# A change to a kernel

A Trainium2 kernel in Tile. Each change is traced through the code before it is run; then its result is given, and at the end why.

## The inputs

From the reference program:

~~~python
kernel_name = 'mk_gnn_ffn_d4_gnn_r16_22e692'
~~~

The reference program's inputs, by name, type and shape:

~~~text
x: float32 [3125, 256]
src: int32 [50000]
dst: int32 [50000]
edge_attr_256: float32 [50000, 256]
L0_gnn_W: float32 [256, 8, 32]
L0_gnn_att_src: float32 [8, 32]
L0_gnn_att_dst: float32 [8, 32]
L0_gnn_bias: float32 [256]
L0_ffn_gate_w: float32 [256, 16]
L0_ffn_gate_b: float32 [16]
L0_ffn_w1: float32 [16, 256, 512]
L0_ffn_b1: float32 [16, 512]
L0_ffn_w2: float32 [16, 512, 256]
L0_ffn_b2: float32 [16, 256]
L0_ffn_gamma: float32 [256]
L0_ffn_beta: float32 [256]
L1_gnn_W: float32 [8, 256, 32]
L1_gnn_a_src: float32 [8, 32]
L1_gnn_a_dst: float32 [8, 32]
L1_ffn_Wr: float32 [256, 8]
L1_ffn_br: float32 [8]
L1_ffn_W1: float32 [8, 256, 512]
L1_ffn_b1: float32 [8, 512]
L1_ffn_W2: float32 [8, 512, 256]
L1_ffn_b2: float32 [8, 256]
L1_ffn_gamma: float32 [256]
L1_ffn_beta: float32 [256]
L2_gnn_W1: float32 [256, 8, 32]
L2_gnn_a_src1: float32 [8, 32]
L2_gnn_a_dst1: float32 [8, 32]
L2_gnn_b1: float32 [256]
L2_gnn_W2: float32 [256, 1, 256]
L2_gnn_a_src2: float32 [1, 256]
L2_gnn_a_dst2: float32 [1, 256]
L2_gnn_b2: float32 [256]
L2_ffn_W_gat: float32 [256, 16]
L2_ffn_att_src: float32 [4, 4]
L2_ffn_att_dst: float32 [4, 4]
L2_ffn_b_gat: float32 [16]
L2_ffn_ln_gamma: float32 [16]
L2_ffn_ln_beta: float32 [16]
L2_ffn_W1: float32 [4, 256, 512]
L2_ffn_b1: float32 [4, 512]
L2_ffn_W2: float32 [4, 512, 256]
L2_ffn_b2: float32 [4, 256]
L2_ffn_edge_index: int32 [2, 65536]
L3_gnn_Wq: float32 [256, 256]
L3_gnn_bq: float32 [256]
L3_gnn_Wk: float32 [256, 256]
L3_gnn_bk: float32 [256]
L3_gnn_Wv: float32 [256, 256]
L3_gnn_bv: float32 [256]
L3_gnn_We: float32 [256, 256]
L3_gnn_Ws: float32 [256, 256]
L3_gnn_bs: float32 [256]
L3_ffn_Wr: float32 [256, 8]
L3_ffn_br: float32 [8]
L3_ffn_W1: float32 [8, 256, 256]
L3_ffn_b1: float32 [8, 256]
L3_ffn_g1: float32 [8, 256]
L3_ffn_be1: float32 [8, 256]
L3_ffn_m1: float32 [8, 256]
L3_ffn_v1: float32 [8, 256]
L3_ffn_W2: float32 [8, 256, 256]
L3_ffn_b2: float32 [8, 256]
L3_ffn_g2: float32 [8, 256]
L3_ffn_be2: float32 [8, 256]
L3_ffn_m2: float32 [8, 256]
L3_ffn_v2: float32 [8, 256]
L3_ffn_Wo: float32 [8, 256, 256]
L3_ffn_bo: float32 [8, 256]
~~~

## The kernel

This version passes the check below. Parts that the changes do not touch are left out, as marked.

~~~python
import math
from contextlib import ExitStack
import concourse.bass as bass
import concourse.tile as tile
from concourse import mybir
from concourse.masks import make_identity
from concourse._compat import with_exitstack
F32 = mybir.dt.float32
BF16 = mybir.dt.bfloat16
I32 = mybir.dt.int32
U32 = mybir.dt.uint32
AF = mybir.ActivationFunctionType
ALU = mybir.AluOpType
AX = mybir.AxisListType
PSUM = bass.MemoryType.PSUM
DRAM = bass.MemoryType.DRAM
P = 128
C = 256
KC = C // P
N = 3125
NT = 25
NP = NT * P
BIG = 1e30
G = 4
GW = 8
GB = 64
GV = 4
NB = 5
KH = 32
HB = 3
HN = 3
SLOTS = [5, 6, 7, 8, 8, 9, 9, 10, 10, 11, 11, 12, 13, 13, 14, 15, 16, 17, 18, 20, 23, 27, 31, 26, 5]
BINS = 2 * KH + 1
BLOCKS = [(b * 512, min(512, NP - b * 512)) for b in range((NP + 511) // 512)]
def pool_of(tc, **kw):
    return tc.tile_pool(reuse_waits="tile", **kw)
# ... lines 37 to 43 left out
class Kernel:
# ... lines 45 to 47 left out
        self.const = ctx.enter_context(pool_of(tc, name="const", bufs=1))
        self.dram = ctx.enter_context(pool_of(tc, name="dram", bufs=1, space=DRAM))
        c = self.const
        self.ident = c.tile([P, P], F32, name="ident")
# ... lines 52 to 54 left out
        self.row = c.tile([P, P], F32, name="row")
        nc.gpsimd.iota(self.row, pattern=[[1, P]], base=0, channel_multiplier=0, allow_small_or_imprecise_dtypes=True)
        self.part = c.tile([P, 1], F32, name="part")
        nc.gpsimd.iota(self.part, pattern=[[0, 1]], base=0, channel_multiplier=1, allow_small_or_imprecise_dtypes=True)
        self.node = c.tile([P, NT], F32, name="node")
        nc.gpsimd.iota(self.node, pattern=[[P, NT]], base=0, channel_multiplier=1, allow_small_or_imprecise_dtypes=True)
        self.before = c.tile([P, P], F32, name="before")
        nc.vector.tensor_scalar(self.before, self.row, self.part, None, op0=ALU.is_lt)
        self.after = c.tile([P, P], F32, name="after")
        nc.vector.tensor_scalar(self.after, self.row, self.part, None, op0=ALU.is_gt)
# ... lines 65 to 72 left out
        self.xs = c.tile([P, NT, C], F32, name="xs")
# ... lines 74 to 79 left out
        src = bass.AP(tensor=ap.tensor, offset=ap.offset, ap=[[0, P], [1, width]])
# ... lines 81 to 87 left out
        with pool_of(tc, name=name + "_l", bufs=1) as lp, pool_of(tc, name=name + "_p", bufs=1, space=PSUM) as pp:
# ... lines 89 to 96 left out
    def stats(self, pool, src, t0, n, name):
        nc = self.nc
        mv = pool.tile([P, n, 2], F32, name=name + "_mv", bufs=NT // n)
# ... lines 100 to 103 left out
        rs = pool.tile([P, n], F32, name=name + "_rs", bufs=NT // n)
# ... lines 105 to 107 left out
    def norm(self, pool, z):
        for t0 in range(0, NT, NB):
            mv, rs = self.stats(pool, self.xs, t0, NB, "ln")
# ... lines 111 to 113 left out
    def transposed(self, psum, z, zT, then=None):
# ... lines 115 to 125 left out
    def scatter(self, table, idx, in_, group):
        i = self.nc.gpsimd.indirect_dma_start(
            out=table, out_offset=bass.IndirectOffsetOnAxis(ap=idx, axis=0), in_=in_, in_offset=None)
        self.tc.declare_no_dep(i.ins, group=group, reason="every edge or node has a row of its own")
        self.tc.add_to_no_dep_group(group, i.ins)
        return i
    def edges_by_destination(self, name, src_ap, dst_ap, E, zc):
        nc, tc = self.nc, self.tc
        L = Edges()
        T = L.T = (E + P - 1) // P
# ... lines 136 to 143 stand in the diff
        with pool_of(tc, name="s0", bufs=1) as sp:
            L.tab = sp.tile([P, T, 3], I32, name="tab")
            dst = sp.tile([P, T], I32, name="dst")
            src = sp.tile([P, T], I32, name="src")
            if rest:
                nc.vector.memset(dst[96:, :], NP - 1)
                nc.vector.memset(src[96:, :], 0)
# ... lines 151 to 165 left out
            with pool_of(tc, name="sp0", bufs=1, space=PSUM) as pp:
# ... lines 167 to 176 left out
                L.wrong = self.const.tile([1, 1], I32, name="wrong")
                nc.vector.tensor_copy(L.wrong, total)
            r = nc.values_load(L.wrong[0:1, 0:1], min_val=0, max_val=P)
# ... lines 180 to 186 stand in the diff
            L.all = self.dram.tile([P, T, 3], I32, name=name + "_all")
            nc.sync.dma_start(out=L.all, in_=L.tab)
            with pool_of(tc, name="bp", bufs=1, space=PSUM) as pp:
                for _ in self.bounds(L, sp, pp, table, dstf):
# ... lines 191 to 196 left out
    def counting_sort(self, L, src, dst, dstf):
        nc, tc = self.nc, self.tc
        T, Ep, name = L.T, L.Ep, L.name
        table = self.dram.tile([Ep, 3], I32, name=name + "_table")
        with pool_of(tc, name="s1", bufs=1) as sp, pool_of(tc, name="s2", bufs=2) as wp:
# ... lines 202 to 233 left out
                po = pp.tile([32, 1], F32, name="po")
# ... lines 235 to 247 left out
                    hp = pp.tile([32, G, P], F32, name="hp", bufs=1)
# ... lines 249 to 292 left out
        def exchange(src, dst, h, flip, in_psum=False):
# ... lines 294 to 331 left out
    def sort_packed(self, name, src_ap, dst_ap, E, zc):
        nc, tc = self.nc, self.tc
        L = Edges()
        T = L.T = E // P
        L.Ep = E
        L.name, L.zc, L.group, L.heads = name, zc, GB, 4
        self.edge_tiles(L)
        with ExitStack() as scope:
# ... lines 340 to 357 left out
            L.table = self.dram.tile([P, T], F32, name=name + "_dst")
            nc.sync.dma_start(out=L.table, in_=dstf)
            L.sources = self.dram.tile([P, T], I32, name=name + "_src")
            nc.sync.dma_start(out=L.sources, in_=ij[:, 0, :])
        return L
    def sorted_bounds(self, L, sp, pp):
        dstf = sp.tile([P, L.T], F32, name="dstf3")
        self.nc.sync.dma_start(out=dstf, in_=L.table)
        yield from self.bounds(L, sp, pp, L.table, dstf)
# ... lines 367 to 374 stand in the diff
        nc.vector.memset(dnext, -5.0)
        nc.sync.dma_start(out=dnext[: P - 1, :], in_=L.table[1:, 0:1])
        self.marks(L, sp, dstf, dnext)
    def bounds(self, L, sp, pp, table, dstf):
        nc, tc, T, Ep = self.nc, self.tc, L.T, L.Ep
        heads = pp.tile([P, P], F32, name="heads")
        nc.tensor.transpose(heads, dstf[:, 0:1].to_broadcast([P, P]), self.ident)
# ... lines 382 to 388 left out
        at = sp.tile([P, NT], I32, name="at")
# ... lines 390 to 407 left out
        nc.vector.tensor_scalar(nxt, self.row, 1.0, self.part, op0=ALU.add, op1=ALU.is_equal)
# ... lines 409 to 422 left out
        nc.vector.scalar_tensor_tensor(dump, self.node, float(Ep), first, op0=ALU.add, op1=ALU.subtract)
# ... lines 424 to 438 left out
        nc, const, T, zc, name = self.nc, self.const, L.T, L.zc, L.name
        L.first = const.tile([P, NT], I32, name=name + "_first")
        L.end = const.tile([P, NT], I32, name=name + "_end")
        L.dst0 = const.tile([P, 1], I32, name=name + "_dst0")
        L.Z = self.dram.tile([L.Ep + NP, zc], F32, name=name + "_Z")
# ... lines 444 to 447 left out
    def mark_tiles(self, L, pool):
        T, name = L.T, L.name
        L.keep = pool.tile([P, T], F32, name=name + "_keep")
        L.cont = pool.tile([P, 1], F32, name=name + "_cont")
        NG = (T + L.group - 1) // L.group
        L.penG = pool.tile([P, NG * L.heads * (L.group + 1) + 1], F32, name=name + "_penG")
        L.CM = pool.tile([P, P], F32, name=name + "_CM")
        L.fix = pool.tile([P, 1], I32, name=name + "_fix")
        L.penL = pool.tile([8, P + 1], F32, name=name + "_penL")
    def chain_marks(self, L, sp, dstf):
        nc, tc, T = self.nc, self.tc, L.T
        GW, GH = L.group, L.heads
# ... lines 460 to 469 left out
        with pool_of(tc, name="cmp", bufs=1, space=PSUM) as pp:
# ... lines 471 to 487 left out
        nc, tc, T = self.nc, self.tc, L.T
# ... lines 489 to 497 left out
        S = self.S = Rows()
        const = self.const
        NR = HB + NT
        S.src = const.tile([P, S.total], I32, name="r_src")
        S.pen = const.tile([P, S.total], F32, name="r_pen")
        S.at = const.tile([P, len(S.groups)], I32, name="r_at")
        S.id = const.tile([P, NT], I32, name="r_id")
        S.to = const.tile([P, HN, HB * P], F32, name="r_to")
        S.of = const.tile([P, HB, HN, P], F32, name="r_of")
        S.head = const.tile([P, HB], F32, name="r_head")
        S.many = const.tile([P, HN], F32, name="r_many")
        S.penH = const.tile([8, HB * P + 1], F32, name="r_penH")
        S.bad = const.tile([1, 1], I32, name="r_bad")
# ... lines 511 to 520 left out
        nc.vector.tensor_scalar(real, self.node, float(N), None, op0=ALU.is_lt)
        data = new([P, NT, 3], "r_data")
# ... lines 523 to 537 left out
        after, ones = new([P, P], "r_after", BF16), new([P, P], "r_ones", BF16)
# ... lines 539 to 569 left out
        at = keep.rearrange("p b t -> p (b t)").rearrange("p (t b) -> p t b", b=BINS)
# ... lines 571 to 576 left out
        table = self.dram.tile([NP, 3], F32, name="r_table")
# ... lines 578 to 586 left out
        fb = NT - HN
        nh = n[:, fb:]
        nc.vector.tensor_scalar(S.many, nh, 0.0, None, op0=ALU.is_gt)
# ... lines 590 to 592 left out
        ps = pp.tile([P, 2, HN], F32, name="r_small", bufs=1)
# ... lines 594 to 613 left out
        of = pp.tile([P, HB, 3], F32, name="r_small", bufs=1)
# ... lines 615 to 617 left out
        row = new([P, HB, 3], "r_row")
# ... lines 619 to 628 left out
        nc.vector.tensor_scalar(S.head, part, 0.0, None, op0=ALU.is_equal)
# ... lines 630 to 663 left out
        ps = pp.tile([1, 1], F32, name="r_small", bufs=1)
# ... lines 665 to 687 left out
        nc, tc, T = self.nc, self.tc, L.T
        table = self.dram.tile([NP, L.zc], F32, name=tag + "_D")
# ... lines 690 to 692 left out
        with pool_of(tc, name=tag + "z", bufs=1) as sp:
# ... lines 694 to 706 left out
        with pool_of(tc, name=tag + "aw", bufs=2) as sp:
# ... lines 708 to 716 left out
        nc, tc, T, Ep = self.nc, self.tc, L.T, L.Ep
# ... lines 718 to 723 left out
        with pool_of(tc, name=tag + "k", bufs=1) as kp:
# ... lines 725 to 736 left out
                zT = sp.tile([P, KC, NP], F32, name="zT")
# ... lines 738 to 779 left out
    def weigh(self, L, carry, vp, pp, t, n, l, g, H, dh):
        nc = self.nc
        W = H * (dh + 1)
        vals = lambda x: x.rearrange("p n (h d) -> p n h d", h=H)
        flat = lambda x: x.rearrange("p h n -> p (h n)")
        heads = lambda x: x.rearrange("p (h d) -> p h d", h=H)
        prev = None
        if carry is None:
            nc.vector.memset(l[:, :, 0:1], -BIG)
        else:
            nc.vector.tensor_copy(l[:, :, 0:1], carry[1])
        if n < GW:
            nc.vector.memset(l[:, :, n + 1 :], -BIG)
        o = t // GW * 8 * (GW + 1)
        n1 = H * (GW + 1)
        f = vp.tile([P, n1], F32, name="f")
        m = vp.tile([P, H, GW + 1], F32, name="m")
        nc.vector.tensor_tensor_scan(f, L.penG[:, o : o + n1], flat(l), -BIG, op0=ALU.add, op1=ALU.max)
        nc.vector.tensor_tensor_scan(
            flat(m)[:, ::-1], L.penG[:, o + 1 : o + 1 + n1][:, ::-1], f[:, ::-1], -BIG, op0=ALU.add, op1=ALU.max)
        d = vp.tile([P, H, GW + 1], F32, name="d")
        nc.vector.tensor_tensor(d, l, m, ALU.subtract)
        e = pp.tile([P, H, GW + 1], F32, name="e", bufs=1)
        nc.scalar.activation(e, d, AF.Exp)
        nc.scalar.copy(g[:, :n, W:].rearrange("p n h -> p h n"), m[:, :, 1 : n + 1])
        if carry is not None:
            prev = vp.tile([P, W], F32, name="acc")
            nc.vector.tensor_tensor(heads(prev), heads(carry[0]), e[:, :, 0:1].to_broadcast([P, H, dh + 1]), ALU.mult)
        for j0 in range(0, n, GV):
            k = min(GV, n - j0)
            v = pp.tile([P, GV, W], F32, name="v", bufs=1)
            nc.vector.tensor_tensor(
                vals(v)[:, :k], vals(g[:, j0 : j0 + k, :W]),
                e[:, :, j0 + 1 : j0 + k + 1].rearrange("p h n -> p n h").unsqueeze(3).to_broadcast([P, k, H, dh + 1]), ALU.mult)
            for j in range(k):
                to = g[:, j0 + j, :W]
                if prev is None:
                    nc.vector.tensor_copy(to, v[:, j, :])
                else:
                    nc.vector.scalar_tensor_tensor(
                        to, prev, L.keep[:, t + j0 + j : t + j0 + j + 1], v[:, j, :], op0=ALU.mult, op1=ALU.add)
                prev = to
        return prev, m[:, :, n : n + 1]
# ... lines 823 to 828 left out
        with pool_of(tc, name=tag + "n", bufs=3) as np_, pool_of(tc, name=tag + "np", bufs=1, space=PSUM) as pp:
# ... lines 830 to 861 left out
    def join_chunks(self, L, tag, OUT, R, mR, H, dh):
# ... lines 863 to 866 left out
        with pool_of(tc, name=tag + "j", bufs=1) as sp, pool_of(tc, name=tag + "jp", bufs=1, space=PSUM) as pp:
            F = sp.tile([P, W + H], F32, name="fixrow")
# ... lines 869 to 902 left out
        def load(w):
            self.nc.sync.dma_start(out=w[:, :, :Fh], in_=ap.rearrange("(k p) f -> p k f", p=P))
        return load
    def add_to_x(self, t, v):
        self.nc.vector.tensor_tensor(self.xs[:, t, :], self.xs[:, t, :], v, ALU.add)
# ... lines 908 to 916 left out
        with pool_of(tc, name="g0", bufs=1) as sp:
# ... lines 918 to 927 left out
        with pool_of(tc, name="g1", bufs=1) as sp:
            def load(w):
                for k in range(KC):
                    nc.sync.dma_start(
                        out=w[:, k, :C].rearrange("p (h d) -> p h d", h=8),
                        in_=a["L1_gnn_W"][:, k * P : (k + 1) * P, :].rearrange("h p d -> p h d"))
# ... lines 934 to 939 left out
        with pool_of(tc, name="g2", bufs=1) as sp:
# ... lines 941 to 954 left out
    def gnn3_edges(self, L):
        nc, tc, a, T, Ep = self.nc, self.tc, self.a, L.T, L.Ep
        H, dh = 8, 32
# ... lines 958 to 963 left out
        with pool_of(tc, name="g3t", bufs=1) as sp, pool_of(tc, name="g3tp", bufs=2, space=PSUM) as pp:
# ... lines 965 to 978 left out
            zT = sp.tile([P, KC, NP], F32, name="zT")
# ... lines 980 to 997 left out
            self.transposed(pp, z, zT, project)
        with pool_of(tc, name="g3k", bufs=1) as kp:
            R = kp.tile([P, W], F32, name="R")
            mR = kp.tile([P, H], F32, name="mR")
            we = kp.tile([P, KC, C], F32, name="we")
# ... lines 1003 to 1008 stand in the diff
                pairs = [(t, j) for t in range(0, T, GW) for j in range(0, min(GW, T - t), 2)]
                at, proj = {}, {}
                def project(i):
# ... lines 1012 to 1014 left out
                    n = min(GW, T - t)
                    if j == 0:
                        at[t] = vp.tile([P, GW, C], F32, name="at", bufs=2)
# ... lines 1018 to 1065 left out
        self.E = self.dram.tile([E, C], F32, name="E")
# ... lines 1067 to 1122 left out
    def gnn3_rows(self):
# ... lines 1124 to 1129 left out
        with pool_of(tc, name="r3t", bufs=1) as sp, pool_of(tc, name="r3tp", bufs=2, space=PSUM) as pp:
# ... lines 1131 to 1140 left out
            zT = sp.tile([P, KC, NP], F32, name="zT")
            def project(t):
                o = sp.tile([P, 4, C], F32, name="qskv", bufs=3)
                for i in (0, 2):
                    ps = pp.tile([P, 2, C], F32, name=f"ps{i}")
                    for k in range(KC):
                        nc.tensor.matmul(ps, zT[:, k, t * P : (t + 1) * P], w[:, k, i : i + 2, :], start=(k == 0), stop=(k == KC - 1))
                    nc.vector.tensor_tensor(o[:, i : i + 2, :], ps, b[:, i : i + 2, :], ALU.add)
                nc.vector.tensor_tensor(o[:, 1, :], o[:, 1, :], self.xs[:, t, :], ALU.add)
# ... lines 1150 to 1158 stand in the diff
        bo = f3.tile([8, C], F32, name="bo")
        nc.sync.dma_start(out=bo, in_=a["L3_ffn_bo"])
        self.bn3 = []
        EC = 16
        for i in "12":
            cols = self.columns(f3, [a[f"L3_ffn_{x}{i}"] for x in ("b", "g", "be", "m", "v")], EC, "bn" + i)
            b_, ga, be, m_, v_ = (cols[:, j * EC : (j + 1) * EC] for j in range(5))
            nc.scalar.activation(v_, v_, AF.Sqrt, bias=self.eps3)
            nc.vector.reciprocal(v_, v_)
            nc.vector.tensor_tensor(v_, v_, ga, ALU.mult)
            nc.vector.tensor_tensor(b_, b_, m_, ALU.subtract)
            nc.vector.tensor_tensor(b_, b_, v_, ALU.mult)
# ... lines 1171 to 1184 stand in the diff
                self.gather(qh[:, t, :], row_of(QX), S.id[:, fb + t : fb + t + 1])
# ... lines 1186 to 1231 stand in the diff
                    for b_ in range(HB):
                        nc.tensor.transpose(ps[:, b_ * P : (b_ + 1) * P], mh[:, b_, :], self.ident)
                    self.mT = vp.tile([H, HB * P], F32, name="mT", bufs=1)
                    nc.scalar.copy(self.mT, ps)
# ... lines 1236 to 1246 left out
                def scale():
                    v = sums[:, :, :C].rearrange("p b (h d) -> p b h d", h=H)
                    nc.vector.tensor_tensor(v, v, ms.unsqueeze(3).to_broadcast([P, HB, H, dh]), ALU.mult)
                    w_ = sums[:, :, C : C + H]
                    nc.vector.tensor_tensor(w_, w_, ms, ALU.mult)
                def total(t):
                    ps = misc([P, C + 2 * H])
# ... lines 1254 to 1259 stand in the diff
                n, t0 = len(u), u[0]
                mv = mvs.pop(t0)
                hold = {}
                def root():
                    rs = hold["rs"] = vp.tile([P, 4], F32, name="rs")
                    hold["z"] = vp.tile([P, 4, C], F32, name="z4", bufs=1)
                    nc.scalar.activation(rs[:, :n], mv[:, :n, 1], AF.Sqrt, bias=self.eps5)
                def norm(j):
                    rs, z = hold["rs"], hold["z"]
# ... lines 1269 to 1303 stand in the diff
                    k = min(2, n - j0)
# ... lines 1305 to 1319 stand in the diff
                light = i >= HB
# ... lines 1321 to 1328 stand in the diff
                    else:
                        x = qx if t < fb else qh[:, t - fb, :]
                        nc.scalar.copy(q_, x[:, :C])
# ... lines 1332 to 1340 stand in the diff
                nc.vector.tensor_tensor(k_, k_, q_.unsqueeze(1).to_broadcast([P, n, C]), ALU.mult)
                l = vp.tile([P, H, GW + 1], F32, name="l")
# ... lines 1343 to 1345 left out
                nc.vector.tensor_tensor(ln, ln, S.pen[:, o : o + n].unsqueeze(1).to_broadcast([P, H, n]), ALU.add)
# ... lines 1347 to 1369 left out
                if was is not None:
# ... lines 1371 to 1373 left out
                    nc.vector.tensor_tensor(heads(scaled), heads(was), e0.unsqueeze(2).to_broadcast([P, H, dh]), ALU.mult)
                    old = vp.tile([P, H], F32, name="old")
# ... lines 1376 to 1382 stand in the diff
                for j, x in enumerate(terms):
                    nc.tensor.matmul(acc, self.ident, x, start=(j == 0), stop=(j == len(terms) - 1))
                if last and not light:
                    nc.scalar.copy(sums[:, i, :C], acc)
                    nc.scalar.copy(sums[:, i, C : C + H], den)
                    nc.scalar.copy(mh[:, i, :], m)
                    if i == HB - 1:
                        todo += many_join()
                elif last:
                    def finish(t=t, den=den, acc=acc):
                        u = unit_of[t]
                        r = vp.tile([P, H], F32, name="r")
                        nc.vector.tensor_scalar(r, den, 1e-16, None, op0=ALU.add)
                        nc.vector.reciprocal(r, r)
                        nc.vector.tensor_tensor(heads(ys), heads(acc), r.unsqueeze(2).to_broadcast([P, H, dh]), ALU.mult)
                        nc.vector.tensor_tensor(self.xs[:, t, :], self.xs[:, t, :], ys, ALU.add)
                        if u[0] not in mvs:
# ... lines 1400 to 1412 stand in the diff
        w = s.shape[2]
        mx = pool.tile([P, n, 8], F32, name=tag + "_mx")
# ... lines 1415 to 1450 left out
    def experts(self, E, F, load1, load2, func, b1, g, zT, acc, tag, beside):
        nc, tc = self.nc, self.tc
        FC = F // P
        with pool_of(tc, name=tag + "b", bufs=1) as bp, pool_of(tc, name=tag + "bp", bufs=1, space=PSUM) as bpp, \
                pool_of(tc, name=tag + "w", bufs=2) as wp, pool_of(tc, name=tag + "h", bufs=2) as hp, \
                pool_of(tc, name=tag + "wp", bufs=3, space=PSUM) as pp:
            work = beside(bp, bpp)
            for e in range(E):
                w1 = wp.tile([P, KC, F], F32, name="w1")
                w2 = wp.tile([P, FC, C], F32, name="w2")
                load1(e, w1)
                load2(e, w2)
                for b0, n in BLOCKS:
                    hT = hp.tile([P, FC, 512], F32, name="hT")
                    for f in range(FC):
                        ps = pp.tile([P, 512], F32, name="ps1")
                        for k in range(KC):
                            nc.tensor.matmul(ps[:, :n], w1[:, k, f * P : (f + 1) * P], zT[:, k, b0 : b0 + n], start=(k == 0), stop=(k == KC - 1))
                        nc.scalar.activation(hT[:, f, :n], ps[:, :n], func, bias=b1[:, e * FC + f : e * FC + f + 1])
                    for i in range(n // P):
                        t = b0 // P + i
                        po = pp.tile([P, C], F32, name="ps2")
                        for f in range(FC):
                            nc.tensor.matmul(po, hT[:, f, i * P : (i + 1) * P], w2[:, f, :], start=(f == 0), stop=(f == FC - 1))
                        nc.vector.scalar_tensor_tensor(acc[:, t, :], po, g(e, t), acc[:, t, :], op0=ALU.mult, op1=ALU.add)
                    for _ in range(6):
                        next(work, None)
            for _ in work:
                pass
# ... lines 1480 to 1504 left out
    def ffn0(self, beside):
        nc, tc, a = self.nc, self.tc, self.a
        E, F = 16, 512
# ... lines 1508 to 1516 left out
    def routed_experts(self, sp, z, ix, pr, beside):
        nc, tc, a = self.nc, self.tc, self.a
        E, F, TS = 16, 512, 256
        FC = F // P
# ... lines 1521 to 1595 left out
        NI = TS // P
# ... lines 1597 to 1650 left out
    def ffn1(self, beside):
        nc, tc, a = self.nc, self.tc, self.a
        E, F = 8, 512
        FC = F // P
# ... lines 1655 to 1681 left out
            def index(e, per, k, i0):
                t = sp.tile([P, 1], I32, name=f"idx{i0}_{e}_{k}")
                f = sp.tile([P, 1], F32, name=f"idf{i0}_{e}_{k}")
                nc.vector.tensor_scalar(f, ixf[:, 0, e : e + 1], float(per), float(k * P), op0=ALU.mult, op1=ALU.add)
                nc.vector.tensor_tensor(t, f, self.part, ALU.add)
                return t
# ... lines 1688 to 1713 left out
    def ffn2(self, L):
        nc, tc, a, T, Ep = self.nc, self.tc, self.a, L.T, L.Ep
        E, F, H, dh = 4, 512, 4, 4
        FC = F // P
# ... lines 1718 to 1724 left out
        with pool_of(tc, name="f2", bufs=1) as sp:
# ... lines 1726 to 1730 left out
            every = lambda i: rows[:, i, :].unsqueeze(1).to_broadcast([P, NT, S])
# ... lines 1732 to 1746 left out
            zT = sp.tile([P, KC, NP], F32, name="zT")
            with pool_of(tc, name="f2z", bufs=1) as zp, pool_of(tc, name="f2tp", bufs=3, space=PSUM) as pp:
# ... lines 1749 to 1751 left out
                def project(t):
                    ps = pp.tile([P, S + 2 * H], F32, name="hps")
                    for k in range(KC):
                        nc.tensor.matmul(ps, zT[:, k, t * P : (t + 1) * P], w[:, k, :], start=(k == 0), stop=(k == KC - 1))
                    nc.scalar.copy(vals(hs[:, t : t + 1, :W])[:, 0, :, :dh], ps[:, :S].rearrange("p (h d) -> p h d", h=H))
                    nc.vector.tensor_copy(hs[:, t, W:], ps[:, S : S + H])
                    nc.vector.tensor_copy(D[:, t, :H], ps[:, S + H :])
                self.transposed(pp, z, zT, project)
# ... lines 1760 to 1765 stand in the diff
                    tc.manual_schedule(engines={mybir.EngineType.DVE, mybir.EngineType.Activation}):
                ad = ep.tile([P, T, L.zc], F32, name="ad")
                self.spread(L, D, ad, H, "f2")
                units = [(e, b0, n) for e in range(E) for b0, n in BLOCKS]
                weights = {}
                def expert(e, b0, n):
# ... lines 1772 to 1778 left out
                    hT = wp.tile([P, FC, 512], F32, name="hT")
# ... lines 1780 to 1784 left out
                    for i in range(n // P):
                        po = pp.tile([P, C], F32, name="ps2")
# ... lines 1787 to 1792 left out
                        if i % 2 or i == n // P - 1:
                            at = b0 + i // 2 * 2 * P
# ... lines 1795 to 1873 left out
    def ffn3_edges(self):
        nc, tc, a = self.nc, self.tc, self.a
        E, EC = 8, 16
        with pool_of(tc, name="f3", bufs=1) as sp:
# ... lines 1878 to 1896 left out
            with pool_of(tc, name="f3w", bufs=2) as wp, pool_of(tc, name="f3h", bufs=2) as hp, \
                    pool_of(tc, name="f3wp", bufs=3, space=PSUM) as pp:
                for e in range(E):
# ... lines 1900 to 1904 left out
                    for b0, n in BLOCKS:
                        cur, at = zT, b0
                        for l in range(2):
                            hT = hp.tile([P, KC, 512], F32, name=f"hT{l}")
                            for f in range(KC):
# ... lines 1910 to 1912 left out
                                c0 = e * KC + f
                                nc.scalar.activation(hT[:, f, :n], ps[:, :n], AF.Relu, bias=bn[l][1][:, c0 : c0 + 1], scale=bn[l][0][:, c0 : c0 + 1])
                            cur, at = hT, 0
                        for i in range(n // P):
                            t = b0 // P + i
                            po = pp.tile([P, C], F32, name="ps2")
                            for k in range(KC):
# ... lines 1920 to 1961 stand in the diff
        nc.sync.dma_start(out=self.out[:full].rearrange("(t p) c -> p t c", p=P), in_=self.xs[:, : NT - 1, :])
        nc.sync.dma_start(out=self.out[full:], in_=self.xs[: N - full, NT - 1, :])
@with_exitstack
# ... lines 1965 to 1972 stand in the diff
            B = k.sort_packed("B", a["L2_ffn_edge_index"][0], a["L2_ffn_edge_index"][1], 65536, 4)
        k.ffn0(lambda sp, pp: k.sorted_bounds(B, sp, pp))
        k.gnn1(A)
        k.ffn1(lambda sp, pp: k.rows(A, a["src"], 50000, sp, pp))
        k.gnn2(A)
    k.ffn2(B)
    r = tc.nc.values_load(k.S.bad[0:1, 0:1], min_val=0, max_val=P)
    with tc.If(r > 0) as way:
        k.gnn3_edges(A)
# ... lines 1982 to 1990 stand in the diff
    import concourse.bacc as _bacc
    from concourse.bass_utils import run_bass_kernel_spmd as _run
# ... lines 1993 to 2003 left out
~~~

## The check

Each version is built for the chip and then run in the instruction-level simulator with its race detector on. The run must end, and the outputs must be finite and agree with the reference within bounds. A version can fail by a data race, a semaphore race, a deadlock, NaN or inf, wrong values, a read of memory that it has not written, or a refusal by the build. The simulator fills memory that was never written with NaN and refuses most reads of bytes that still belong to an earlier tile. Tile gives a tile its slot at its first write; tiles of one tag take their slots in the order in which the code first writes them, while other ready work may be reordered; a deadlock over slots is found when the kernel is built. The race detector takes semaphore waits and drains, with what follows from them, as order. Queue order serves between TensorE's matmuls and transposes, except in the row-tile case below; on another engine it does not order a compute instruction's write after an earlier compute instruction's read, whatever the distance. It also counts as data races, when nothing orders them, two engines on one PSUM bank and 32-partition quadrant, reads included; two matmuls from different row tiles of one tiling mode into one bank and quadrant; and two Pool instructions in which different Q7 cores both read or both write the same 16 partitions, the cores being counted from each operand's start partition. A wait on an engine's compute instruction covers its earlier compute instructions. Most reads of SBUF or PSUM bytes last written under another tensor's name are refused, padding included.

## Change 1, to the kernel above

~~~diff
--- before.py
+++ after.py
@@ -136,8 +136,8 @@
         Ep = L.Ep = T * P
         L.name, L.zc, L.group, L.heads = name, zc, GW, 8
         self.edge_tiles(L)
-        self.mark_tiles(L, self.const)
-        L.src = self.const.tile([P, T], I32, name=name + "_src")
+        self.mark_tiles(L, self.lists)
+        L.src = self.lists.tile([P, T], I32, name=name + "_src")
         L.firstf = self.const.tile([P, NT], F32, name=name + "_firstf")
         L.deg = self.const.tile([P, NT], F32, name=name + "_deg")
         full, rest = divmod(E, T)
@@ -180,7 +180,7 @@
             with tc.If(r > 0):
                 self.counting_sort(L, src, dst, dstf)
             nc.vector.tensor_copy(dstf, L.tab[:, :, 1])
-            table = self.dram.tile([P, T], F32, name=name + "_dst")
+            table = L.table = self.dram.tile([P, T], F32, name=name + "_dst")
             nc.sync.dma_start(out=table, in_=dstf)
             nc.vector.tensor_copy(L.src, L.tab[:, :, 0])
             nc.vector.tensor_copy(L.dst0, L.tab[:, 0, 1:2])
@@ -367,8 +367,6 @@
     def sorted_marks(self, L, pool, sp):
         nc = self.nc
         self.mark_tiles(L, pool)
-        L.src = pool.tile([P, L.T], I32, name=L.name + "_src")
-        nc.sync.dma_start(out=L.src, in_=L.sources)
         dstf = sp.tile([P, L.T], F32, name="dstf4")
         nc.sync.dma_start(out=dstf, in_=L.table)
         dnext = sp.tile([P, 1], F32, name="dnext")
@@ -1003,6 +1001,8 @@
             nc.sync.dma_start(out=we, in_=a["L3_gnn_We"].rearrange("(k p) f -> p k f", p=P))
             tab = kp.tile([P, T, 3], I32, name="tab")
             nc.sync.dma_start(out=tab, in_=L.all)
+            with pool_of(tc, name="g3m", bufs=1) as mp:
+                self.sorted_marks(L, kp, mp)
             rows = OUT[:Ep].rearrange("(p t) w -> p t w", p=P)
             with pool_of(tc, name="g3v", bufs=3) as vp, pool_of(tc, name="g3vp", bufs=1, space=PSUM) as pp, \
                     tc.manual_schedule(engines={mybir.EngineType.DVE, mybir.EngineType.Activation}):
@@ -1150,9 +1150,8 @@
                 nc.sync.dma_start(out=QX[t * P : (t + 1) * P], in_=o[:, :2, :])
                 nc.sync.dma_start(out=KV[t * P : (t + 1) * P], in_=o[:, 2:, :])
             self.transposed(pp, z, zT, project)
-        f3 = self.f3 = self.tc_scope.enter_context(pool_of(tc, name="f3", bufs=1))
-        self.zT3 = f3.tile([P, KC, NP], F32, name="zT")
-        self.g3 = f3.tile([P, NT, 8], F32, name="g")
+        scope = ExitStack()
+        f3 = scope.enter_context(pool_of(tc, name="f3", bufs=1))
         wr = f3.tile([P, KC, 8], F32, name="gw")
         nc.sync.dma_start(out=wr, in_=a["L3_ffn_Wr"].rearrange("(k p) e -> p k e", p=P))
         br = self.bcast_row(f3, a["L3_ffn_br"], 8, "gb")
@@ -1171,14 +1170,15 @@
             nc.vector.tensor_tensor(b_, b_, be, ALU.add)
             self.bn3.append((v_, b_))
         fb = NT - HN
-        order = list(range(HB)) + [HB + t for t in [fb - 1] + list(range(fb, NT)) + list(range(fb - 2, -1, -1))]
+        units = [list(range(t, t + 4)) for t in range(0, fb - 2, 4)] + [[fb - 2, fb - 1], [NT - 1, fb], [fb + 1]]
+        order = [HB + t for u in units[:-3] for t in u] + list(range(HB)) + [HB + t for u in units[-3:] for t in u]
         steps = [(i, s0, n, g) for i in order for g, (i_, s0, n) in enumerate(S.groups) if i_ == i]
         pairs = [(q, j) for q, (_, _, n, _) in enumerate(steps) for j in range(0, n, 2)]
         first_pair = [pairs.index((q, 0)) for q in range(len(steps))]
-        units = [[0]] + [list(range(t, t + 4)) for t in range(1, NT, 4)]
         unit_of = {t: u for u in units for t in u}
         M0 = -0.1 * BIG
         with pool_of(tc, name="r3v", bufs=2) as vp, pool_of(tc, name="r3vp", bufs=2, space=PSUM) as pp, \
+                pool_of(tc, name="r3w", bufs=4) as wp, pool_of(tc, name="r3h", bufs=2) as hp, \
                 tc.manual_schedule(engines={mybir.EngineType.DVE, mybir.EngineType.Activation, mybir.EngineType.PE, mybir.EngineType.Pool}):
             qh = vp.tile([P, HN, 2 * C], F32, name="qh", bufs=1)
             for t in range(HN):
@@ -1186,46 +1186,50 @@
             sums = vp.tile([P, HB, C + 2 * H], F32, name="many", bufs=1)
             mh = vp.tile([P, HB, H], F32, name="manym", bufs=1)
             tot = vp.tile([P, HN, C + 2 * H], F32, name="tot", bufs=1)
-            got, todo, done, mvs = {}, [], set(), {}
-            qs = pp.tile([P, 2, C], F32, name="qs", bufs=1)
-            accs = pp.tile([P, 2, C], F32, name="accs", bufs=1)
+            got, todo, done, mvs, joined = {}, [], set(), {}, set()
+            qa = pp.tile([P, 2, C], F32, name="qa", bufs=1)
+            q_, acc_ = qa[:, 0, :], qa[:, 1, :]
             small = pp.tile([P, 512], F32, name="small", bufs=1)
             n1 = H * (GW + 1)
             es = [small[:, i * n1 : (i + 1) * n1].rearrange("p (h n) -> p h n", h=H) for i in range(2)]
             ms = small[:, 2 * n1 : 2 * n1 + HB * H].rearrange("p (b h) -> p b h", h=H)
             ys = small[:, C:]
-            turns = dict(q=0)
-            misc = lambda shape: pp.tile(shape, F32, name=f"misc{shape[0]}_{shape[-1]}_{len(shape)}", tag="misc")
+            misc = lambda shape: pp.tile(shape, F32, name=f"misc{shape[0]}_{shape[-1]}_{len(shape)}", tag="misc", bufs=1)
             def fetch(q):
                 if q >= len(steps):
                     return
                 i, s0, n, g = steps[q]
                 kv = vp.tile([P, GW, 2, C], F32, name="kv", bufs=3)
-                e = vp.tile([P, GW, C], F32, name="e_", bufs=3)
+                e = vp.tile([P, GW, C], F32, name="e_", bufs=2)
                 qx = None
                 if s0 == 0 and HB <= i < HB + fb:
-                    qx = vp.tile([P, 2 * C], F32, name="qx", bufs=3)
+                    qx = vp.tile([P, 2 * C], F32, name="qx", bufs=2)
                     self.gather(qx, row_of(QX), S.id[:, i - HB : i - HB + 1])
                 self.gather(e[:, :n, :].rearrange("p n c -> p (n c)"), self.E, S.at[:, g : g + 1])
                 for j in range(n):
                     o = S.start[i] + s0 + j
                     self.gather(kv[:, j].rearrange("p i c -> p (i c)"), row_of(KV), S.src[:, o : o + 1])
                 got[q] = kv, e, qx
-            copies = {}
+            copies, room = {}, [0.0]
             def ahead(p):
                 if p >= len(pairs):
                     return
                 q, j = pairs[p]
                 n = min(2, steps[q][2] - j)
-                pe = pp.tile([P, 2, C], F32, name="pe", bufs=3)
+                pe = pp.tile([P, 2, C], F32, name="pe", bufs=2)
                 nc.scalar.copy(pe[:, :n, :], got[q][1][:, j : j + n, :])
                 copies[p] = pe
             def add(q, j):
                 n = min(2, steps[q][2] - j)
+                room[0] += n * 1.05
+                while slots and room[0] > 0:
+                    room[0] -= slot()
+                if not slots:
+                    room[0] = 0.0
                 p = first_pair[q] + j // 2
                 kv = got[q][0][:, j : j + n]
                 nc.vector.tensor_tensor(kv, kv, copies.pop(p)[:, :n, :].unsqueeze(2).to_broadcast([P, n, 2, C]), ALU.add)
-                ahead(p + 3)
+                ahead(p + 2)
             def many_join():
                 def turn():
                     ps = misc([H, HB * P])
@@ -1254,6 +1258,7 @@
                     for b_ in range(HB):
                         nc.tensor.matmul(ps, S.of[:, b_, t, :], sums[:, b_, :], start=(b_ == 0), stop=(b_ == HB - 1))
                     nc.scalar.copy(tot[:, t, :], ps)
+                    joined.add(t)
                     nc.vector.tensor_scalar(tot[:, t, C + H :], tot[:, t, C + H :], S.many[:, t : t + 1], M0, op0=ALU.add, op1=ALU.max)
                 return [turn, chain, back, scale] + [lambda t=t: total(t) for t in range(HN)]
             def next_layer(u):
@@ -1269,35 +1274,38 @@
                     if j == 0:
                         nc.vector.reciprocal(rs[:, :n], rs[:, :n])
                     nc.vector.tensor_scalar(
-                        z[:, j, :], self.xs[:, t0 + j, :], mv[:, j, 0:1], rs[:, j : j + 1], op0=ALU.subtract, op1=ALU.mult)
+                        z[:, j, :], self.xs[:, u[j], :], mv[:, j, 0:1], rs[:, j : j + 1], op0=ALU.subtract, op1=ALU.mult)
                 def turn(j):
                     z = hold["z"]
                     ps = misc([P, KC, P])
                     for k in range(KC):
                         nc.tensor.transpose(ps[:, k, :], z[:, j, k * P : (k + 1) * P], self.ident)
-                    nc.scalar.copy(self.zT3[:, :, (t0 + j) * P : (t0 + j + 1) * P], ps)
+                    if j == 0:
+                        hold["zT"] = vp.tile([P, KC, 4 * P], F32, name="zT3", bufs=3)
+                    nc.scalar.copy(hold["zT"][:, :, j * P : (j + 1) * P], ps)
                 def logits():
                     ps = misc([P, 4, H])
                     for j in range(n):
                         for k in range(KC):
                             nc.tensor.matmul(
-                                ps[:, j, :], self.zT3[:, k, (t0 + j) * P : (t0 + j + 1) * P], wr[:, k, :], start=(k == 0), stop=(k == KC - 1))
-                    nc.vector.tensor_tensor(self.g3[:, t0 : t0 + n, :], ps[:, :n, :], br.unsqueeze(1).to_broadcast([P, n, H]), ALU.add)
+                                ps[:, j, :], hold["zT"][:, k, j * P : (j + 1) * P], wr[:, k, :], start=(k == 0), stop=(k == KC - 1))
+                    hold["g"] = g = vp.tile([P, 4, H], F32, name="g4", bufs=3)
+                    nc.vector.tensor_tensor(g[:, :n, :], ps[:, :n, :], br.unsqueeze(1).to_broadcast([P, n, H]), ALU.add)
                 def soft():
-                    g = self.g3[:, t0 : t0 + n, :]
+                    g = hold["g"][:, :n, :]
                     m = hold["m"] = vp.tile([P, 4], F32, name="gm")
                     nc.vector.tensor_reduce(m[:, :n], g, AX.X, ALU.max)
                     nc.vector.tensor_tensor(g, g, m[:, :n].unsqueeze(2).to_broadcast([P, n, H]), ALU.subtract)
                     nc.scalar.activation(g, g, AF.Exp)
                 def soft2():
-                    g, m = self.g3[:, t0 : t0 + n, :], hold["m"]
+                    g, m = hold["g"][:, :n, :], hold["m"]
                     nc.vector.tensor_reduce(m[:, :n], g, AX.X, ALU.add)
                     nc.vector.reciprocal(m[:, :n], m[:, :n])
                     nc.vector.tensor_tensor(g, g, m[:, :n].unsqueeze(2).to_broadcast([P, n, H]), ALU.mult)
                 def weights():
                     ps = misc([H, 4, P])
                     for j in range(n):
-                        nc.tensor.transpose(ps[:, j, :], self.g3[:, t0 + j, :], self.ident)
+                        nc.tensor.transpose(ps[:, j, :], hold["g"][:, j, :], self.ident)
                     gT = hold["gT"] = vp.tile([H, 4, P], F32, name="gT", bufs=1)
                     nc.scalar.copy(gT[:, :n, :], ps[:, :n, :])
                 def bias(j0):
@@ -1305,15 +1313,85 @@
                     ps = misc([P, 2, C])
                     for j in range(k):
                         nc.tensor.matmul(ps[:, j, :], hold["gT"][:, j0 + j, :], bo, start=True, stop=True)
-                    x = self.xs[:, t0 + j0 : t0 + j0 + k, :]
-                    nc.vector.tensor_tensor(x, x, ps[:, :k, :], ALU.add)
+                    for j in range(k):
+                        self.add_to_x(u[j0 + j], ps[:, j, :])
                 return [root] + [lambda j=j: norm(j) for j in range(n)] + [lambda j=j: turn(j) for j in range(n)] + \
-                    [logits, soft, soft2, weights] + [lambda j=j: bias(j) for j in range(0, n, 2)]
+                    [logits, soft, soft2, weights] + [lambda j=j: bias(j) for j in range(0, n, 2)] + \
+                    [lambda: slots.extend(experts(u, hold))]
+            slots, behind, later, weights_of = [], [], [], {}
+            E = 8
+            def load(i):
+                if i >= len(units) * E // 2 or i in weights_of:
+                    return
+                weights_of[i] = []
+                for e in (i * 2 % E, i * 2 % E + 1):
+                    w = wp.tile([P, 3, KC, C], F32, name="w")
+                    for k, x in enumerate(("W1", "W2", "Wo")):
+                        nc.sync.dma_start(out=w[:, k], in_=a["L3_ffn_" + x][e].rearrange("(k p) f -> p k f", p=P))
+                    weights_of[i].append(w)
+            def experts(u, hold):
+                n = len(u) * P
+                at = units.index(u) * E // 2
+                for pair in range(E // 2):
+                    es_ = (2 * pair, 2 * pair + 1)
+                    h = {}
+                    def product(e, l, f, pair=pair, h=h):
+                        if l == 0 and f == 0:
+                            load(at + pair + e % 2)
+                        w = weights_of[at + pair][e % 2]
+                        if f == 0:
+                            h[e, l] = hp.tile([P, KC, 4 * P], F32, name=f"hT{l}")
+                        x = hold["zT"] if l == 0 else h[e, 0]
+                        ps = pp.tile([P, 4 * P], F32, name="fp", bufs=3)
+                        for k in range(KC):
+                            nc.tensor.matmul(ps[:, :n], w[:, l, k, f * P : (f + 1) * P], x[:, k, :n], start=(k == 0), stop=(k == KC - 1))
+                        return ps
+                    def relu(ps, e, l, f, h=h):
+                        c = e * KC + f
+                        nc.scalar.activation(h[e, l][:, f, :n], ps[:, :n], AF.Relu, bias=self.bn3[l][1][:, c : c + 1], scale=self.bn3[l][0][:, c : c + 1])
+                    def result(e, j0, pair=pair, h=h):
+                        w = weights_of[at + pair][e % 2]
+                        ps = pp.tile([P, 4 * P], F32, name="fp", bufs=3)
+                        for j in range(j0, min(j0 + 2, len(u))):
+                            for k in range(KC):
+                                nc.tensor.matmul(
+                                    ps[:, (j - j0) * C : (j - j0 + 1) * C], h[e, 1][:, k, j * P : (j + 1) * P], w[:, 2, k, :],
+                                    start=(k == 0), stop=(k == KC - 1))
+                        return ps
+                    def weigh(ps, e, j0):
+                        for j in range(j0, min(j0 + 2, len(u))):
+                            x = self.xs[:, u[j], :]
+                            nc.vector.scalar_tensor_tensor(
+                                x, ps[:, (j - j0) * C : (j - j0 + 1) * C], hold["g"][:, j, e : e + 1], x, op0=ALU.mult, op1=ALU.add)
+                        if e == E - 1 and j0 + 2 >= len(u):
+                            later.extend(u)
+                    for l in range(2):
+                        for e in es_:
+                            for f in range(KC):
+                                yield n / 512 * 1.75, lambda e=e, l=l, f=f, g=product: g(e, l, f), lambda ps, e=e, l=l, f=f, g=relu: g(ps, e, l, f)
+                    for e in es_:
+                        for j0 in range(0, len(u), 2):
+                            yield min(2, len(u) - j0) * 0.87, lambda e=e, j0=j0, g=result: g(e, j0), lambda ps, e=e, j0=j0, g=weigh: g(ps, e, j0)
+            def slot():
+                cost, make, read_ = slots.pop(0)
+                if len(behind) > 1:
+                    ps, read = behind.pop(0)
+                    read(ps)
+                behind.append((make(), read_))
+                return cost
+            def results_out():
+                if later:
+                    t = later.pop(0)
+                    n = min(P, N - t * P)
+                    nc.gpsimd.indirect_dma_start(
+                        out=self.out, out_offset=bass.IndirectOffsetOnAxis(ap=S.id[:n, t : t + 1], axis=0),
+                        in_=self.xs[:n, t, :], in_offset=None)
+            load(0)
             fetch(0)
             fetch(1)
-            for p in range(3):
+            for p in range(2):
                 ahead(p)
-            m = den = acc = before = q_ = None
+            m = den = acc = before = None
             added = 0
             for st, (i, s0, n, g_) in enumerate(steps):
                 kv, e_, qx = got[st]
@@ -1321,8 +1399,6 @@
                 t = i - HB
                 last = s0 + n == S.sizes[i]
                 if s0 == 0:
-                    q_ = qs[:, turns["q"] % 2, :]
-                    turns["q"] += 1
                     if not light:
                         for j in range(HN):
                             nc.tensor.matmul(q_, S.to[:, j, i * P : (i + 1) * P], qh[:, j, :C], start=(j == 0), stop=(j == HN - 1))
@@ -1332,9 +1408,11 @@
                         nc.scalar.copy(self.xs[:, t, :], x[:, C:])
                     m = den = acc = before = None
                     if light and t >= fb:
-                        assert len(todo) <= 1 or t > fb
+                        assert joined == set(range(HN))
                         m, den, before = tot[:, t - fb, C + H :], tot[:, t - fb, C : C + H], tot[:, t - fb, :C]
                 fetch(st + 2)
+                results_out()
+                room[0] += 1.5
                 for j in range(added, n, 2):
                     add(st, j)
                 k_ = kv[:, :n, 0, :]
@@ -1376,7 +1454,7 @@
                     nc.vector.tensor_tensor(old, den, e0, ALU.mult)
                     nc.vector.tensor_tensor(new, new, old, ALU.add)
                 den = new
-                acc = accs[:, st % 2, :]
+                acc = acc_
                 terms = [kv[:, j, 1, :] for j in range(n)]
                 if was is not None:
                     terms.insert(0, scaled)
@@ -1400,13 +1478,22 @@
                             mvs[u[0]] = vp.tile([P, 4, 2], F32, name="mv", bufs=3)
                         st_ = vp.tile([P, 6], F32, name="st")
                         nc.vector.bn_stats(st_, self.xs[:, t, :])
-                        nc.vector.bn_aggr(mvs[u[0]][:, t - u[0], :], st_)
+                        nc.vector.bn_aggr(mvs[u[0]][:, u.index(t), :], st_)
                         done.add(t)
                         if done.issuperset(u):
                             todo.extend(next_layer(u))
                     todo.insert(0, finish)
-            while todo:
-                todo.pop(0)()
+            while todo or slots or behind or later:
+                if todo:
+                    todo.pop(0)()
+                for _ in range(2):
+                    if slots:
+                        slot()
+                if behind and not slots and not todo:
+                    ps, read = behind.pop(0)
+                    read(ps)
+                results_out()
+        scope.close()
     def top2(self, pool, s, E, g, tag):
         nc = self.nc
         n = s.shape[1]
@@ -1760,6 +1847,8 @@
                 nc.sync.dma_start(out=HT.rearrange("(t p) c -> p t c", p=P), in_=hs)
             with pool_of(tc, name="f2m", bufs=1) as mp:
                 self.sorted_marks(L, sp, mp)
+                L.src = sp.tile([P, T], I32, name=L.name + "_src")
+                nc.sync.dma_start(out=L.src, in_=L.sources)
             with pool_of(tc, name="f2e", bufs=1) as ep, pool_of(tc, name="f2v", bufs=2) as vp, \
                     pool_of(tc, name="f2w", bufs=2) as wp, pool_of(tc, name="f2wp", bufs=3, space=PSUM) as pp, \
                     pool_of(tc, name="f2fp", bufs=1, space=PSUM) as fp, \
@@ -1920,42 +2009,6 @@
                                 nc.tensor.matmul(po, cur[:, k, i * P : (i + 1) * P], w[2][:, k, :], start=(k == 0), stop=(k == KC - 1))
                             nc.vector.scalar_tensor_tensor(
                                 self.xs[:, t, :], po, g[:, t, e : e + 1], self.xs[:, t, :], op0=ALU.mult, op1=ALU.add)
-    def ffn3_rows(self):
-        nc, tc, a = self.nc, self.tc, self.a
-        E = 8
-        with pool_of(tc, name="f3w", bufs=1) as wp, pool_of(tc, name="f3h", bufs=2) as hp, \
-                pool_of(tc, name="f3wp", bufs=3, space=PSUM) as pp:
-            w = wp.tile([P, E, 3, KC, C], F32, name="w")
-            for e in range(E):
-                for i, x in enumerate(("W1", "W2", "Wo")):
-                    nc.sync.dma_start(out=w[:, e, i], in_=a["L3_ffn_" + x][e].rearrange("(k p) f -> p k f", p=P))
-            for t0 in list(range(NT - 4, 0, -4)) + [0]:
-                m = 4 if t0 else 1
-                for e in range(E):
-                    cur, at, n = self.zT3, t0 * P, m * P
-                    for l in range(2):
-                        hT = hp.tile([P, KC, 512], F32, name=f"hT{l}")
-                        for f in range(KC):
-                            ps = pp.tile([P, 512], F32, name="ps1")
-                            for k in range(KC):
-                                nc.tensor.matmul(ps[:, :n], w[:, e, l, k, f * P : (f + 1) * P], cur[:, k, at : at + n], start=(k == 0), stop=(k == KC - 1))
-                            c0 = e * KC + f
-                            nc.scalar.activation(hT[:, f, :n], ps[:, :n], AF.Relu, bias=self.bn3[l][1][:, c0 : c0 + 1], scale=self.bn3[l][0][:, c0 : c0 + 1])
-                        cur, at = hT, 0
-                    for i in range(m):
-                        t = t0 + i
-                        po = pp.tile([P, C], F32, name="ps2")
-                        for k in range(KC):
-                            nc.tensor.matmul(po, cur[:, k, i * P : (i + 1) * P], w[:, e, 2, k, :], start=(k == 0), stop=(k == KC - 1))
-                        nc.vector.scalar_tensor_tensor(
-                            self.xs[:, t, :], po, self.g3[:, t, e : e + 1], self.xs[:, t, :], op0=ALU.mult, op1=ALU.add)
-                for t in range(t0, t0 + m):
-                    n = min(P, N - t * P)
-                    i = nc.gpsimd.indirect_dma_start(
-                        out=self.out, out_offset=bass.IndirectOffsetOnAxis(ap=self.S.id[:n, t : t + 1], axis=0),
-                        in_=self.xs[:n, t, :], in_offset=None)
-                    tc.declare_no_dep(i.ins, group="r_out", reason="every node has a row of its own")
-                    tc.add_to_no_dep_group("r_out", i.ins)
     def store(self):
         full = N // P * P
         nc = self.nc
@@ -1965,8 +2018,8 @@
 def tile_kernel(ctx: ExitStack, tc: tile.TileContext, a, out):
     k = Kernel(tc, ctx, a, out)
     k.start_features(50000)
-    A = k.edges_by_destination("A", a["src"], a["dst"], 50000, 8)
-    with pool_of(tc, name="z", bufs=1) as zp:
+    with pool_of(tc, name="lists", bufs=1) as k.lists, pool_of(tc, name="z", bufs=1) as zp:
+        A = k.edges_by_destination("A", a["src"], a["dst"], 50000, 8)
         k.z = zp.tile([P, NT, C], F32, name="z")
         with pool_of(tc, name="s4", bufs=1) as k.sort_pool, pool_of(tc, name="sortp", bufs=1, space=PSUM) as k.sort_psum:
             k.gnn0(A)
@@ -1982,9 +2035,7 @@
         k.ffn3_edges()
         k.store()
     with way.Else():
-        with ExitStack() as k.tc_scope:
-            k.gnn3_rows()
-            k.ffn3_rows()
+        k.gnn3_rows()
 _OUT = ((N, C), "float32")
 def kernel(**inputs):
     import numpy as _np
~~~

### Trace

**Step 1. The diff, hunk by hunk.**
- 136: A's mark tiles and `L.src` move from `self.const` to `self.lists`.
- 180: `L.table` also names A's DRAM destination table.
- 367 and 1760: the `L.src` load leaves `sorted_marks` and goes into `ffn2`, pool `sp`.
- 1003: `gnn3_edges` rebuilds A's marks into `kp`, with scratch pool `g3m`.
- 1150: `f3` becomes a local scope; the full `zT3` and `g3` go.
- 1171: new `order` and `units`; pools `r3w` (4) and `r3h` (2).
- 1186: PSUM `qs` and `accs` become one tile `qa`; `misc` has 1 buffer, `pe` 2; `e_` and `qx` have 2. `add` now runs expert slots.
- 1254 to 1305: `joined`; `zT3` and `g4` per unit, 3 buffers each; rows indexed by `u[j]`.
- 1313: expert generator, `load`, `slot`, `results_out`.
- 1321 to 1400: single `q_` and `acc_`; the assert on `joined`; a draining loop.
- 1920 and 1965 on: `ffn3_rows` goes; A is built inside `lists`.

**Step 2. Lifetime of `lists`.** The pool closes after `gnn2(A)`. Who reads A's `penG`, `keep` or `src` later? `ffn2` takes B, whose marks are made in its own `sp`. `gnn3_edges(A)` calls `self.sorted_marks(L, kp, mp)` before `g3v`, so `weigh` reads tiles in `kp`. That routine needs `L.table`, which the 180 hunk sets. Its edge loop uses `tab`, loaded from `L.all`. The body of `marks` is left out; whether it reads `L.src` cannot be seen. For B, `L.src` is loaded right after the marks, before `f2e`.

**Step 3. A pool `z` open below `s0`.** `k.z` is created after `edges_by_destination`. Inner pools open first, but `self.const` likewise receives `L.wrong` while `sp` and `pp` are open, so a lower pool may gain tiles late.

**Step 4. SBUF in the rows phase.** Gone: `zT3` 25,600 B, `g3` 800, one `e_` 8,192, one `qx` 2,048, and the lists: `penG` (49·72+1)·4 = 14,116, `keep` and `src` 1,564 each, `CM` 512, `penL` 516. Sum about 54.9 KB. Added: `w` 4·6,144 = 24,576, `hT0` and `hT1` 2·2·4,096 = 16,384, `zT3` 3·4,096 = 12,288, `g4` 384. Sum about 53.6 KB. The phase does not grow.

**Step 5. PSUM.** `qa` is 2·256·4 = 2,048 B, one bank; `small` 1, `misc` 1, `pe` 2, `fp` 3. That makes 8, and the Trainium skill gives 8 banks per partition in its PSUM page.

**Step 6. `q_` and `acc_` in one bank.** Can a `start` for one destroy the other? A first matmul clears bits and not data, by the same page. The heavy `q_` group runs to `stop` before the `acc` group opens, and the `acc` group closes within its step. TensorE issues both in program order. ACT's copy into `q_`, DVE's reads and PE's writes all name one tile, so same-bank accesses are serialized.

**Step 7. One accumulator.** Within a node, `scaled` is read out of the old `acc` before the matmuls, and it is a term of them, so the true dependency holds the write. Between nodes, `finish` reads `acc` late. It goes to the head of `todo`; the pop sits in left-out lines. No printed line after the matmuls pops during a step, so a pop must come before the next step's matmuls, and `finish` is its first item. For the last node the draining loop pops it first.

**Step 8. The order and `joined`.** fb = 22. Units are 0–3 through 16–19, [20,21], [24,22], [23]. The order is t = 0..19, heavy 0..2, then 20, 21, 24, 22, 23. `tot` is first needed at t = 24. The seven join items must pop by then, behind older layer items. The old assert made seven items nearly vanish in t = 21's four steps, so about two pops a step. At two pops a step, at the end of t = 19 (38 steps, 76 pops of which five find nothing, about 100 items with finishes) some 29 remain. Heavy steps plus 3 + 4 for t = 20 and 21 must clear 36. Heavy sizes are unseen; with 32 each (KH) that is 12 steps, and 38 pops less one finish (t = 20) is 37. Tight, yet sufficient under that reading; the exact rate is not printed.

**Step 9. `e_` with two buffers.** `fetch(st + 2)` needs the slot of step st, some of whose pairs are copied by later ACT instructions. Is there a cycle? Pool stops at that gather. ACT's copies need `pe` slots, freed by DVE adds on `kv[st]`, gathered earlier. Relus before them need PE products, weights (Sync queue) and `zT3`. Nothing needs a later Pool instruction. Step 0: n = 5, pairs 0 and 1 copied up front, pair 2 inside `add(0, 0)`. No cycle. `qx` is read before the fetch that reuses it.

**Step 10. Expert pipeline.** `slot` reads the oldest once two are behind, then makes one, so two `fp` tiles are held and the third is free. Slot 5 (e0, l=1) comes after reads 1–3 and needs 1–2. Slot 7 needs 3–4, reads 1–5 done. Slot 9 needs 5–6, reads 1–7 done. For a single-result unit slot 10 needs 7–8, reads 1–8 done. `hT` of a pair is reused after its l=1 or result matmuls were issued. `w`: pair p+1 loads at the odd expert's first product; its slots belonged to pair p−1, whose results were already emitted. The last index is stopped by `i >= len(units) * E // 2`.

**Step 11. `zT3`, `g4`, `mv` with three buffers.** Unit a must be drained before unit a+3. A unit costs 48·1.75 = 84; a step of eight gives about 9.9. At two pops a step, unit 0 enters near step 15 and drains near 27, while unit 3's `turn` comes near step 40. Unit 4 drains before unit 7, in the tail. `mv` is read by `norm` well before the third next unit.

**Step 12. Closures and values.** `pair` and `h` are bound as defaults; `u.index(t)` and `u[j]` replace contiguous offsets, right for [24,22]. Short units read only `n` columns that `turn` wrote. Norm, bias and weighted sums reach `xs` in that order. `later` receives a unit only after expert 7's last `weigh`. Every t is stored, with 53 rows for t = 24.

**Step 13. Output scatter.** The no-dependency declaration is gone, so successive scatters gain order rather than lose it. Each reads `xs` after DVE's tracked write. Each vector instruction takes one PSUM tensor input (`ps` beside `xs`).

**Step 14. Weighing.** No fault follows from a printed line. The riskiest access is the deferred read of the single `acc_`, closed by `todo.insert(0, finish)`; the tightest build condition is the `joined` assert, whose margin depends on unseen sizes. The forecast is a pass.

Verdict before the run: it passes the check (chance of passing: 75 in 100).

### Result

The version passed the check. It also gave the right result on a Trainium2 chip.

## Why change 1 passed

A near version read memory that it had not written, or went out of bounds:

~~~text
RuntimeError: Attempt to read data for sbuf tensor hT1_50747 (id: 5763) accessed memory that's potentially conflicting with
  - hT1_50206 (line 1343, id: 5690)
~~~

From that version to this one:

~~~diff
--- before.py
+++ after.py
@@ -1374,19 +1374,17 @@
                             yield min(2, len(u) - j0) * 0.87, lambda e=e, j0=j0, g=result: g(e, j0), lambda ps, e=e, j0=j0, g=weigh: g(ps, e, j0)
             def slot():
-                cost, make, read = slots.pop(0)
-                behind.append((make(), read))
-                if len(behind) > 2:
+                cost, make, read_ = slots.pop(0)
+                if len(behind) > 1:
                     ps, read = behind.pop(0)
                     read(ps)
+                behind.append((make(), read_))
                 return cost
             def results_out():
-                while later:
+                if later:
                     t = later.pop(0)
                     n = min(P, N - t * P)
-                    i = nc.gpsimd.indirect_dma_start(
+                    nc.gpsimd.indirect_dma_start(
                         out=self.out, out_offset=bass.IndirectOffsetOnAxis(ap=S.id[:n, t : t + 1], axis=0),
                         in_=self.xs[:n, t, :], in_offset=None)
-                    tc.declare_no_dep(i.ins, group="r_out", reason="every node has a row of its own")
-                    tc.add_to_no_dep_group("r_out", i.ins)
             load(0)
             fetch(0)
@@ -1486,5 +1484,5 @@
                             todo.extend(next_layer(u))
                     todo.insert(0, finish)
-            while todo or slots or behind:
+            while todo or slots or behind or later:
                 if todo:
                     todo.pop(0)()
@@ -1495,6 +1493,5 @@
                     ps, read = behind.pop(0)
                     read(ps)
-                if len(later):
-                    results_out()
+                results_out()
         scope.close()
     def top2(self, pool, s, E, g, tag):
~~~

Each expert slot issues matmuls. For a product slot a later `read` writes their relu into `hT0` or `hT1`; for a result slot it adds to `xs`. Emission order therefore decides whether a second-layer product or a result is preceded by the relu it consumes.

The tightest case is a unit of one or two nodes: `[20, 21]`, `[24, 22]`, `[23]`. Each pair then has eight product slots and only two result slots. Slot 10, expert e1's result, contracts both halves of `hT1`, which the reads of slots 7 and 8 write.

Here `if len(behind) > 1:` pops and reads before `behind.append((make(), read_))`. Slot 10 is made after read 8, so both halves are written. Four-node units have two result slots per expert, which gives slack.

The near version ran `behind.append((make(), read))` first, then read once `len(behind) > 2`. Slot 10 was made with only reads 1–7 done, so the second half of the new `hT1` was unwritten. The refusal of `hT1_50747` against `hT1_50206` fits this. The message names no matmul, but the count places it in a short unit: in a four-node unit e1's first result is slot 11, which the near version made after read 8. The code fixes the order; the refusal of bytes still belonging to an earlier tile is the stated checker rule.

The trace in hindsight. The forecast was right. Step 10 decided it: "For a single-result unit slot 10 needs 7–8, reads 1–8 done", which is exactly what the near version lacked. Step 14 ranked the deferred `acc_` read as riskiest, while the near failure lay in the slot order that step 10 had already closed.

Step 8 rests on a guess of two pops a step and on heavy sizes of 32. Step 7 infers a pop from left-out lines, and step 11's step numbers depend on unseen rates. Step 2 left open whether `marks` reads `L.src`. The pass shows that the `joined` assert held, that the build found room and no slot cycle, and that the moved `L.src` did no harm here.

To carry over. When a software pipeline delays the write-back of each product, count for the shortest group of slots whether every write-back a product consumes is emitted before that product. Swapping make and read shifts that distance by one.
